# Pacing the indirect embedding gathers on the GpSimd queue

A Trainium2 kernel in raw Bass, reviewed for correctness before it was run.

## The reference

~~~python
import numpy as np
import jax
import jax.numpy as jnp
def _softmax(x, axis=-1):
    return jax.nn.softmax(x, axis=axis)
def _gelu(x):
    return jax.nn.gelu(x, approximate=True)
def _silu(x):
    return jax.nn.silu(x)
def _sigmoid(x):
    return jax.nn.sigmoid(x)
def _layernorm(x, axis=-1, eps=1e-05):
    m = jnp.mean(x, axis=axis, keepdims=True)
    v = jnp.var(x, axis=axis, keepdims=True)
    return (x - m) / jnp.sqrt(v + eps)
def _scatter_add(tgt, idx, src, axis=0):
    return tgt.at[idx].add(src)
def _segment_sum(src, seg, n):
    return jax.ops.segment_sum(src, seg, n)
kernel_name = 'mk_dlrm_tower_d1_rec_r8_5bc315'
def setup_inputs(seed: int=0):
    np.random.seed(seed)
    _w = jnp.asarray
    def _rec_inputs():
        import jax
        import jax.numpy as jnp
        _tk = jax.random.key(seed)
        ids = jnp.stack([jax.random.randint(jax.random.fold_in(_tk, 200 + f), (512,), 0, v, jnp.int32) for f, v in enumerate([12500, 1000, 1250, 12500, 125000, 1250, 12500, 12500, 1250, 1000, 1000, 1000, 1250, 1250, 1250, 1000, 1250, 12500, 1250, 1250, 1250, 1000, 1000, 1250, 1250, 1000])], axis=1)
        tbl_0 = 0.05 * jax.random.normal(jax.random.fold_in(_tk, 500 + 0), (12500, 128), jnp.float32)
        tbl_1 = 0.05 * jax.random.normal(jax.random.fold_in(_tk, 500 + 1), (1000, 128), jnp.float32)
        tbl_2 = 0.05 * jax.random.normal(jax.random.fold_in(_tk, 500 + 2), (1250, 128), jnp.float32)
        tbl_3 = 0.05 * jax.random.normal(jax.random.fold_in(_tk, 500 + 3), (12500, 128), jnp.float32)
        tbl_4 = 0.05 * jax.random.normal(jax.random.fold_in(_tk, 500 + 4), (125000, 128), jnp.float32)
        tbl_5 = 0.05 * jax.random.normal(jax.random.fold_in(_tk, 500 + 5), (1250, 128), jnp.float32)
        tbl_6 = 0.05 * jax.random.normal(jax.random.fold_in(_tk, 500 + 6), (12500, 128), jnp.float32)
        tbl_7 = 0.05 * jax.random.normal(jax.random.fold_in(_tk, 500 + 7), (12500, 128), jnp.float32)
        tbl_8 = 0.05 * jax.random.normal(jax.random.fold_in(_tk, 500 + 8), (1250, 128), jnp.float32)
        tbl_9 = 0.05 * jax.random.normal(jax.random.fold_in(_tk, 500 + 9), (1000, 128), jnp.float32)
        tbl_10 = 0.05 * jax.random.normal(jax.random.fold_in(_tk, 500 + 10), (1000, 128), jnp.float32)
        tbl_11 = 0.05 * jax.random.normal(jax.random.fold_in(_tk, 500 + 11), (1000, 128), jnp.float32)
        tbl_12 = 0.05 * jax.random.normal(jax.random.fold_in(_tk, 500 + 12), (1250, 128), jnp.float32)
        tbl_13 = 0.05 * jax.random.normal(jax.random.fold_in(_tk, 500 + 13), (1250, 128), jnp.float32)
        tbl_14 = 0.05 * jax.random.normal(jax.random.fold_in(_tk, 500 + 14), (1250, 128), jnp.float32)
        tbl_15 = 0.05 * jax.random.normal(jax.random.fold_in(_tk, 500 + 15), (1000, 128), jnp.float32)
        tbl_16 = 0.05 * jax.random.normal(jax.random.fold_in(_tk, 500 + 16), (1250, 128), jnp.float32)
        tbl_17 = 0.05 * jax.random.normal(jax.random.fold_in(_tk, 500 + 17), (12500, 128), jnp.float32)
        tbl_18 = 0.05 * jax.random.normal(jax.random.fold_in(_tk, 500 + 18), (1250, 128), jnp.float32)
        tbl_19 = 0.05 * jax.random.normal(jax.random.fold_in(_tk, 500 + 19), (1250, 128), jnp.float32)
        tbl_20 = 0.05 * jax.random.normal(jax.random.fold_in(_tk, 500 + 20), (1250, 128), jnp.float32)
        tbl_21 = 0.05 * jax.random.normal(jax.random.fold_in(_tk, 500 + 21), (1000, 128), jnp.float32)
        tbl_22 = 0.05 * jax.random.normal(jax.random.fold_in(_tk, 500 + 22), (1000, 128), jnp.float32)
        tbl_23 = 0.05 * jax.random.normal(jax.random.fold_in(_tk, 500 + 23), (1250, 128), jnp.float32)
        tbl_24 = 0.05 * jax.random.normal(jax.random.fold_in(_tk, 500 + 24), (1250, 128), jnp.float32)
        tbl_25 = 0.05 * jax.random.normal(jax.random.fold_in(_tk, 500 + 25), (1000, 128), jnp.float32)
        _rk = jax.random.fold_in(_tk, 7)
        r_dense_features = -0.000520686 + 1.00062 * jax.random.normal(jax.random.fold_in(_rk, 101), (512, 128), jnp.float32)
        W_top1 = 0.0405887 * jax.random.normal(jax.random.fold_in(_tk, 801), (607, 512), jnp.float32)
        W_top2 = 0.0441942 * jax.random.normal(jax.random.fold_in(_tk, 802), (512, 256), jnp.float32)
        W_top3 = 0.0625 * jax.random.normal(jax.random.fold_in(_tk, 803), (256, 1), jnp.float32)
        b_top1 = jnp.zeros((512,), jnp.float32)
        b_top2 = jnp.zeros((256,), jnp.float32)
        return (r_dense_features, ids, tbl_0, tbl_1, tbl_2, tbl_3, tbl_4, tbl_5, tbl_6, tbl_7, tbl_8, tbl_9, tbl_10, tbl_11, tbl_12, tbl_13, tbl_14, tbl_15, tbl_16, tbl_17, tbl_18, tbl_19, tbl_20, tbl_21, tbl_22, tbl_23, tbl_24, tbl_25, W_top1, b_top1, W_top2, b_top2, W_top3)
    r_dense_features, ids, tbl_0, tbl_1, tbl_2, tbl_3, tbl_4, tbl_5, tbl_6, tbl_7, tbl_8, tbl_9, tbl_10, tbl_11, tbl_12, tbl_13, tbl_14, tbl_15, tbl_16, tbl_17, tbl_18, tbl_19, tbl_20, tbl_21, tbl_22, tbl_23, tbl_24, tbl_25, W_top1, b_top1, W_top2, b_top2, W_top3 = _rec_inputs()
    def _L0_rec_setup():
        import jax, jax.numpy as jnp
        import numpy as np
        NUM_SPARSE = 26
        EMBED_DIM = 128
        BATCH = 2048
        key = jax.random.key(seed)
        k1, k2 = jax.random.split(key)
        dense_features = jax.random.normal(k1, (BATCH, EMBED_DIM), dtype=jnp.float32)
        sparse_features = jax.random.normal(k2, (BATCH, NUM_SPARSE, EMBED_DIM), dtype=jnp.float32)
        return {'dense_features': dense_features, 'sparse_features': sparse_features}
    _L0_rec_all = _L0_rec_setup()
    _L0_rec_in = {k: v for k, v in _L0_rec_all.items() if k in ()}
    del _L0_rec_all
    return {'r_dense_features': r_dense_features, 'ids': ids, 'tbl_0': tbl_0, 'tbl_1': tbl_1, 'tbl_2': tbl_2, 'tbl_3': tbl_3, 'tbl_4': tbl_4, 'tbl_5': tbl_5, 'tbl_6': tbl_6, 'tbl_7': tbl_7, 'tbl_8': tbl_8, 'tbl_9': tbl_9, 'tbl_10': tbl_10, 'tbl_11': tbl_11, 'tbl_12': tbl_12, 'tbl_13': tbl_13, 'tbl_14': tbl_14, 'tbl_15': tbl_15, 'tbl_16': tbl_16, 'tbl_17': tbl_17, 'tbl_18': tbl_18, 'tbl_19': tbl_19, 'tbl_20': tbl_20, 'tbl_21': tbl_21, 'tbl_22': tbl_22, 'tbl_23': tbl_23, 'tbl_24': tbl_24, 'tbl_25': tbl_25, 'W_top1': W_top1, 'b_top1': b_top1, 'W_top2': W_top2, 'b_top2': b_top2, 'W_top3': W_top3}
def reference(r_dense_features, ids, tbl_0, tbl_1, tbl_2, tbl_3, tbl_4, tbl_5, tbl_6, tbl_7, tbl_8, tbl_9, tbl_10, tbl_11, tbl_12, tbl_13, tbl_14, tbl_15, tbl_16, tbl_17, tbl_18, tbl_19, tbl_20, tbl_21, tbl_22, tbl_23, tbl_24, tbl_25, W_top1, b_top1, W_top2, b_top2, W_top3):
    import jax
    import jax.numpy as jnp
    def _L0_rec_ref(dense_features, sparse_features):
        import jax, jax.numpy as jnp
        import numpy as np
        NUM_SPARSE = 26
        EMBED_DIM = 128
        BATCH = 2048
        F = NUM_SPARSE + 1
        combined = jnp.concatenate([dense_features[:, None, :], sparse_features], axis=1)
        interactions = jnp.einsum('bfd,bgd->bfg', combined, combined)
        iu, ju = jnp.triu_indices(F, k=1)
        interactions_flat = interactions[:, iu, ju]
        return jnp.concatenate([dense_features, interactions_flat], axis=1)
    e = jnp.stack([tbl_0[ids[:, 0]], tbl_1[ids[:, 1]], tbl_2[ids[:, 2]], tbl_3[ids[:, 3]], tbl_4[ids[:, 4]], tbl_5[ids[:, 5]], tbl_6[ids[:, 6]], tbl_7[ids[:, 7]], tbl_8[ids[:, 8]], tbl_9[ids[:, 9]], tbl_10[ids[:, 10]], tbl_11[ids[:, 11]], tbl_12[ids[:, 12]], tbl_13[ids[:, 13]], tbl_14[ids[:, 14]], tbl_15[ids[:, 15]], tbl_16[ids[:, 16]], tbl_17[ids[:, 17]], tbl_18[ids[:, 18]], tbl_19[ids[:, 19]], tbl_20[ids[:, 20]], tbl_21[ids[:, 21]], tbl_22[ids[:, 22]], tbl_23[ids[:, 23]], tbl_24[ids[:, 24]], tbl_25[ids[:, 25]]], axis=1)
    z = _L0_rec_ref(r_dense_features, e)
    z = z.reshape(z.shape[0], -1)
    h = jnp.concatenate([z, r_dense_features], axis=1)
    h = jnp.maximum(h @ W_top1 + b_top1, 0.0)
    h = jnp.maximum(h @ W_top2 + b_top2, 0.0)
    y = h @ W_top3
    return y
_drawn_inputs = setup_inputs
def setup_inputs(seed=0):
    import zlib
    import numpy as np
    out = dict(_drawn_inputs(seed))
    spreads = {'b_top1': (0.0, 0.1), 'b_top2': (0.0, 0.1)}
    factors = {}
    for name, (base, spread) in spreads.items():
        noise = np.random.default_rng([zlib.crc32(name.encode()), seed]).standard_normal(out[name].shape)
        drawn = base * np.exp(spread * noise) if base else spread * noise
        out[name] = jnp.asarray(drawn.astype(out[name].dtype))
    for name, factor in factors.items():
        out[name] = (out[name] * factor).astype(out[name].dtype)
    return out
~~~

## The kernel before

This version passed the check below.

~~~python
import concourse.bass as bass
from concourse import mybir
from contextlib import ExitStack
F32 = mybir.dt.float32
F32R = mybir.dt.float32r
I32 = mybir.dt.int32
ACT = mybir.ActivationFunctionType
ALU = mybir.AluOpType
P = 128
B = 512
TILES = B // P
ROWS = [12500, 1000, 1250, 12500, 125000, 1250, 12500, 12500, 1250, 1000, 1000, 1000, 1250,
        1250, 1250, 1000, 1250, 12500, 1250, 1250, 1250, 1000, 1000, 1250, 1250, 1000]
NTAB = len(ROWS)
NF = NTAB + 1
SLOTS = 32
ONE_HOT = [1, 9, 10, 11, 2, 15, 5, 21, 22, 25]
GATHERED = [f for f in range(NTAB) if f not in ONE_HOT]
KP = P
CHUNKS = [-(-ROWS[f] // P) for f in ONE_HOT]
MAXC = max(CHUNKS)
CHUNK0 = [sum(CHUNKS[:i]) for i in range(len(ONE_HOT) + 1)]
NOH, NG = len(ONE_HOT), len(GATHERED)
SLOT_FEATURE = [0] + [f + 1 for f in GATHERED] + [f + 1 for f in ONE_HOT]
GROUP, GROUPS_AHEAD = 4, 5
GROUPS = [list(range(a, min(a + GROUP, NG))) for a in range(0, NG, GROUP)]
NGR = len(GROUPS)
NG_COL = NF
QUADS = P // 32
Q = P // QUADS
CHUNK_Q = 8
NCH = Q // CHUNK_Q
FLAT_W = NF - 1
FLAT = NF * FLAT_W
BAND = 14
BAND_ROWS = NF
NBAND = BAND_ROWS * BAND
KT, KR = 3, 9 * BAND
ONE_AT = NBAND - BAND
assert KT * KR == NBAND and BAND_ROWS * NF - BAND < FLAT + BAND
def band_pair(n):
    if n >= ONE_AT:
        return (NF - 1, n - ONE_AT - 1) if n > ONE_AT else None
    row, e = divmod(n, BAND)
    return divmod(NF * (row + 1) - BAND + e, FLAT_W)
HALVES, HB = 2, B // 2
H1, H2 = 512, 256
N1, N2 = H1 // P, H2 // P
K1 = KT + 1
OH_RING, IDS_RING = 8, 4
WARM_UP = 9
def pair_rows_of_w1():
    rows, seen = [], set()
    for k in range(KT):
        for pair in [band_pair(n) for n in range(k * KR, (k + 1) * KR)] + [None] * (P - KR):
            row = None
            if pair and pair[0] != pair[1]:
                i, j = sorted(SLOT_FEATURE[s] for s in pair)
                if (i, j) not in seen:
                    seen.add((i, j))
                    row = P + i * NF - i * (i + 1) // 2 + (j - i - 1)
            rows.append(row)
    assert len(seen) == NF * (NF - 1) // 2
    return rows
BIAS_ROW = ONE_AT // KR * P + ONE_AT % KR
ACT_CHUNK = [(i, c) for i in range(NOH) for c in ((4, 8) if CHUNKS[i] > 8 else (5,))]
DVE_CHUNK = [(i, c) for i in range(NOH) for c in range(CHUNKS[i]) if (i, c) not in ACT_CHUNK]
def chunks_made(chunks, i):
    return len([k for k in chunks if k[0] <= i])
PIECES = [[(0, 4), (4, CHUNKS[0])]] + [[(0, c)] for c in CHUNKS[1:]]
def pieces_split(i, c=None):
    return sum(len(p) for p in PIECES[:i]) + len([p for p in PIECES[i] if c is None or p[0] <= c])
ALL_GROUPS = [(t, g) for t in range(TILES) for g in range(NGR)]
FIRST_TABLE = 1
EARLY = ALL_GROUPS[:NOH - FIRST_TABLE]
REST = {t: [(t, g) for g in range(NGR) if (t, g) not in EARLY] for t in range(TILES)}
AFTER_TABLES = [g for t in range(TILES) for g in REST[t]]
assert len(AFTER_TABLES) == 7
BESIDE_GRAM = {0: [None, None, AFTER_TABLES[0], None], 1: [None, AFTER_TABLES[1], None, None],
               2: [AFTER_TABLES[3], None, None, AFTER_TABLES[4]], 3: []}
AFTER_DENSE, AFTER_LAYER2, LAST_GROUPS = AFTER_TABLES[2:3], AFTER_TABLES[5:6], AFTER_TABLES[6:]
def looks(ks):
    return [("group", *k) for k in ks if k]
LOOK_ORDER = [("dense",)] + looks(EARLY) + looks(BESIDE_GRAM[0]) + looks(BESIDE_GRAM[1])
LOOK_ORDER += [("turn", 0)] + looks(AFTER_DENSE) + [("turn", 1)] + looks(BESIDE_GRAM[2])
LOOK_ORDER += [("layer2", 0, n) for n in range(N2)] + looks(AFTER_LAYER2) + [("turn", 2)] + looks(LAST_GROUPS)
LOOK_ORDER += [("turn", 3)] + [("layer2", 1, n) for n in range(N2)]
LOOK = {what: n for n, what in enumerate(LOOK_ORDER)}
assert FIRST_TABLE == 1 and all(("group", *k) in LOOK for k in ALL_GROUPS)
def look_on_act(what):
    return what[0] == "layer2" or (what[0] == "group" and what[2] % 2 == 1)
LOOK_ACT = [w for w in LOOK_ORDER if look_on_act(w)]
LOOK_DVE = [w for w in LOOK_ORDER if not look_on_act(w)]
LATE_ORDER = [("table", i) for i in range(NOH)]
for _h in range(HALVES):
    LATE_ORDER += [("layer1", _h, 0), ("layer1", _h, 1), ("layer3", _h)]
LATE = {what: n for n, what in enumerate(LATE_ORDER)}
def late_on_act(what):
    return what[0] == "table"
LATE_ACT = [w for w in LATE_ORDER if late_on_act(w)]
LATE_DVE = [w for w in LATE_ORDER if not late_on_act(w)]
ROWS_OUT = 3 * 32 + NF
def build(nc, dense, ids_rows, ids_bcast, tables, padded, w1, w2, b2, w3, out):
    with ExitStack() as ctx:
        def sb(name, shape, dt=F32):
            return ctx.enter_context(nc.sbuf_tensor(name, shape, dt))
        def sem(name):
            return ctx.enter_context(nc.semaphore(name))
        idx = sb("idx", [P, TILES, NTAB], I32)
        ids = sb("ids", [P, IDS_RING, B], I32)
        row0 = {c: sb(f"row_of_partition_{c}", [P, c]) for c in sorted(set(CHUNKS))}
        x_rows = sb("x_rows", [P, TILES, P])
        e_rows = sb("e_rows", [P, GROUPS_AHEAD, GROUP, P])
        table = sb("table", [P, 2, MAXC, P])
        table_hi = sb("table_hi", [P, 2, MAXC, P], F32R)
        table_lo = sb("table_lo", [P, 2, MAXC, P], F32R)
        onehot = sb("onehot", [P, OH_RING, B], F32R)
        distance = sb("distance", [P, 2, B])
        eT = sb("eT", [P, B, SLOTS])
        x_hi = sb("x_hi", [P, B], F32R)
        x_lo = sb("x_lo", [P, B], F32R)
        dots = sb("dots", [P, 2, NG_COL, Q])
        flip = sb("flip", [P, NG_COL, Q])
        flat = sb("flat", [P, NF - BAND + NF * (BAND_ROWS - 1)])
        band = sb("band", [P, 2, NBAND])
        pT_hi = sb("pT_hi", [P, KT, HB], F32R)
        pT_lo = sb("pT_lo", [P, KT, HB], F32R)
        w1_raw = sb("w1_raw", [P, K1 + 1, H1])
        w1_hi = sb("w1_hi", [P, K1, H1], F32R)
        w1_lo = table_lo[:, :, :, :].rearrange("p a c d -> p (a c d)")[:, 0:K1 * H1].rearrange(
            "p (k n) -> p k n", n=H1)
        w2_raw = sb("w2_raw", [P, N1, H2])
        w2_hi = sb("w2_hi", [P, N1, H2], F32R)
        w2_lo = onehot[:, 4:6, :].rearrange("p a (k n) -> p (a k) n", n=H2)
        w3_sb = sb("w3_sb", [P, N2])
        b2_sb = sb("b2_sb", [P, N2])
        h1_hi = onehot[:, 0:2, :].rearrange("p a (k b) -> p (a k) b", b=HB)
        h1_lo = onehot[:, 2:4, :].rearrange("p a (k b) -> p (a k) b", b=HB)
        h2 = sb("h2", [P, N2, HB])
        y = sb("y", [1, B])
        ident = sb("ident", [P, P])
        one_col = sb("one_col", [P, P])
        look = ctx.enter_context(nc.psum_tensor("look", [P, 2, B], F32))
        gram = ctx.enter_context(nc.psum_tensor("gram", [P, 2, CHUNK_Q, P], F32))
        late = ctx.enter_context(nc.psum_tensor("late", [P, 2, B], F32))
        idx_in = sem("idx_in")
        ids_in = [sem(f"ids_in{k}") for k in range(IDS_RING)]
        table0_in = [sem(f"table0_in{k}") for k in range(2)]
        table_in = [sem(f"table_in{k}") for k in range(2)]
        x_in = sem("x_in")
        w_in = sem("w_in")
        rows_in = [[sem(f"rows_in{t}_{g}") for g in range(NGR)] for t in range(TILES)]
        y_out = sem("y_out")
        ident_ready = sem("ident_ready")
        row0_ready = sem("row0_ready")
        pads_ready = sem("pads_ready")
        hi_ready = sem("hi_ready")
        lo_ready = sem("lo_ready")
        distance_ready = sem("distance_ready")
        dots_zero = sem("dots_zero")
        flip_ready = sem("flip_ready")
        flat_ready = sem("flat_ready")
        band_ready = sem("band_ready")
        band_one = sem("band_one")
        act_warm = sem("act_warm")
        onehot_act = sem("onehot_act")
        onehot_dve = sem("onehot_dve")
        onehot_used = sem("onehot_used")
        look_full = sem("look_full")
        look_act = sem("look_act")
        look_dve = sem("look_dve")
        x_hi_ready = sem("x_hi_ready")
        w_sum = sem("w_sum")
        w_hi = sem("w_hi")
        w_lo = sem("w_lo")
        gram_full = sem("gram_full")
        dots_act = sem("dots_act")
        dots_dve = sem("dots_dve")
        late_full = sem("late_full")
        late_act = sem("late_act")
        late_dve = sem("late_dve")
        pT_hi_ready = sem("pT_hi_ready")
        h1_hi_ready = sem("h1_hi_ready")
        block = ctx.enter_context(nc.Block())
        def wait_look_done(eng, what):
            if look_on_act(what):
                eng.wait_ge(look_act, LOOK_ACT.index(what) + 1)
            else:
                eng.wait_ge(look_dve, LOOK_DVE.index(what) + 1)
        def wait_look_full(eng, what):
            eng.wait_ge(look_full, LOOK[what] + 1)
        def wait_late_done(eng, what):
            if late_on_act(what):
                eng.wait_ge(late_act, LATE_ACT.index(what) + 1)
            else:
                eng.wait_ge(late_dve, LATE_DVE.index(what) + 1)
        def wait_late_full(eng, what):
            eng.wait_ge(late_full, LATE[what] + 1)
        def wait_onehot_free(eng, free):
            if free < 0:
                return
            k = max(a for a in range(NOH) if CHUNK0[a] <= free)
            if free == CHUNK0[k + 1] - 1:
                wait_late_full(eng, ("table", k))
            else:
                eng.wait_ge(onehot_used, free + 1 - k)
        @block.sync
        def _(sp):
            def load_table(i):
                c = CHUNKS[i]
                if i >= 2:
                    sp.wait_ge(lo_ready, pieces_split(i - 2))
                sp.dma_start(table[0:KP, i % 2, 0:c, :],
                             padded[i].rearrange("(p c) d -> p c d", c=c)).then_inc(table_in[i % 2], 16)
            def load_ids(i):
                if i >= IDS_RING:
                    sp.wait_ge(onehot_dve, chunks_made(DVE_CHUNK, i - IDS_RING))
                    sp.wait_ge(onehot_act, chunks_made(ACT_CHUNK, i - IDS_RING))
                sp.dma_start(ids[:, i % IDS_RING, :], ids_bcast[ONE_HOT[i]:ONE_HOT[i] + 1, :].to_broadcast([P, B])
                             ).then_inc(ids_in[i % IDS_RING], 16)
            load_ids(0)
            for k, (a, c) in enumerate(PIECES[0]):
                sp.dma_start(table[0:KP, 0, a:c, :], padded[0].rearrange(
                    "(p c) d -> p c d", c=CHUNKS[0])[:, a:c, :]).then_inc(table0_in[k], 16)
            load_ids(1)
            load_table(1)
            sp.dma_start(x_rows[:, :, :], dense.rearrange("(t p) d -> p t d", p=P)).then_inc(x_in, 16)
            load_ids(2)
            load_ids(3)
            for i in range(2, NOH):
                load_table(i)
                if i + 2 < NOH:
                    load_ids(i + 2)
                if i == NOH - 1:
                    sp.dma_start(w1_raw[:, :, :], w1).then_inc(w_in, 16)
                    sp.dma_start(w2_raw[:, :, :], w2).then_inc(w_in, 16)
                    sp.dma_start(b2_sb[:, :], b2).then_inc(w_in, 16)
                    sp.dma_start(w3_sb[:, :], w3).then_inc(w_in, 16)
            wait_late_done(sp, ("layer3", HALVES - 1))
            sp.dma_start(out, y[:, :]).then_inc(y_out, 16)
            sp.wait_ge(y_out, 16)
        @block.gpsimd
        def _(pool):
            for c in sorted(row0):
                pool.iota(row0[c][:, :], pattern=[[1, c]], base=0, channel_multiplier=c,
                          allow_small_or_imprecise_dtypes=True).then_inc(row0_ready, 1)
            pool.memset(one_col[:, :], 1.0).then_inc(ident_ready, 1)
            pool.wait_ge(ident_ready, 1)
            pool.affine_select(out=ident[:, :], in_=one_col[:, :], compare_op=ALU.is_equal, fill=0.0,
                               base=0, pattern=[[-1, P]], channel_multiplier=1).then_inc(ident_ready, 1)
            pool.wait_ge(idx_in, 16)
            for t, g in ALL_GROUPS:
                n = t * NGR + g
                if n >= GROUPS_AHEAD:
                    wait_look_full(pool, ("group", *ALL_GROUPS[n - GROUPS_AHEAD]))
                for s in GROUPS[g]:
                    f = GATHERED[s]
                    pool.indirect_dma_start(
                        out=e_rows[:, n % GROUPS_AHEAD, s % GROUP, :], out_offset=None, in_=tables[f][:, :],
                        in_offset=bass.IndirectOffsetOnAxis(ap=idx[:, t, f:f + 1], axis=0)
                    ).then_inc(rows_in[t][g], 16)
        eT_flat = eT[:, :, :].rearrange("d b s -> d (b s)")
        @block.tensor
        def _(pe):
            def look_bank(what):
                n = LOOK[what]
                if n >= 2:
                    wait_look_done(pe, LOOK_ORDER[n - 2])
                return look[:, n % 2, :]
            def late_bank(what):
                n = LATE[what]
                if n >= 2:
                    wait_late_done(pe, LATE_ORDER[n - 2])
                return late[:, n % 2, :]
            def turn_dense():
                pe.wait_ge(ident_ready, 2)
                pe.wait_ge(x_in, 16)
                bank = look_bank(("dense",))
                for t in range(TILES):
                    last = pe.transpose(bank[:, t * P:(t + 1) * P], x_rows[:, t, :], ident[:, :])
                last.then_inc(look_full, 1)
            def one_hot_product(i):
                bank = late_bank(("table", i))
                for c in range(CHUNKS[i]):
                    if c in [a for a, _ in PIECES[i]]:
                        pe.wait_ge(hi_ready, pieces_split(i, c))
                        pe.wait_ge(lo_ready, pieces_split(i, c))
                    if (i, c) in ACT_CHUNK:
                        pe.wait_ge(onehot_act, ACT_CHUNK.index((i, c)) + 1)
                    else:
                        pe.wait_ge(onehot_dve, DVE_CHUNK.index((i, c)) + 1)
                    hot = onehot[0:KP, (CHUNK0[i] + c) % OH_RING, :]
                    pe.matmul(bank, table_hi[0:KP, i % 2, c, :], hot, start=c == 0, stop=False)
                    last = pe.matmul(bank, table_lo[0:KP, i % 2, c, :], hot, start=False, stop=c == CHUNKS[i] - 1)
                    if c < CHUNKS[i] - 1:
                        last.then_inc(onehot_used, 1)
                last.then_inc(late_full, 1)
            def turn_group(t, g):
                bank = look_bank(("group", t, g))
                pe.wait_ge(rows_in[t][g], 16 * len(GROUPS[g]))
                for k, s in enumerate(GROUPS[g]):
                    last = pe.transpose(bank[:, k * P:(k + 1) * P], e_rows[:, (t * NGR + g) % GROUPS_AHEAD, k, :], ident[:, :])
                last.then_inc(look_full, 1)
            def gram_tile(t):
                upto = LOOK["group", t, NGR - 1]
                if t == 0:
                    wait_late_done(pe, ("table", NOH - 1))
                    pe.wait_ge(pads_ready, 1)
                pe.wait_ge(look_act, len([w for w in LOOK_ACT if LOOK[w] <= upto]))
                pe.wait_ge(look_dve, len([w for w in LOOK_DVE if LOOK[w] <= upto]))
                for c in range(NCH):
                    n = t * NCH + c
                    if n >= 2:
                        pe.wait_ge(dots_act, n - 1)
                        pe.wait_ge(dots_dve, n - 1)
                    for q in range(CHUNK_Q):
                        b = t * P + (c * CHUNK_Q + q) * QUADS
                        last = pe.matmul(gram[0:ROWS_OUT, n % 2, q, 0:QUADS * NG_COL],
                                         eT_flat[:, b * SLOTS:b * SLOTS + ROWS_OUT],
                                         eT[:, b:b + QUADS, 0:NG_COL], start=True, stop=True)
                    last.then_inc(gram_full, 1)
                    if c < len(BESIDE_GRAM[t]) and BESIDE_GRAM[t][c]:
                        turn_group(*BESIDE_GRAM[t][c])
            def turn_pairs(t):
                bank = look_bank(("turn", t))
                pe.wait_ge(band_ready, 2 * (t + 1))
                for k in range(KT):
                    last = pe.transpose(bank[0:KR, k * P:(k + 1) * P], band[:, t % 2, k * KR:(k + 1) * KR], ident[:, :])
                last.then_inc(look_full, 1)
            def layer1_out(bank, n):
                return bank[:, (n % 2) * HB:(n % 2 + 1) * HB]
            def layer1_dense(h):
                if h == 0:
                    pe.wait_ge(w_hi, K1)
                    pe.wait_ge(w_lo, K1)
                cols = slice(h * HB, (h + 1) * HB)
                for i in range(2):
                    bank = late_bank(("layer1", h, i))
                    for n in (2 * i, 2 * i + 1):
                        o, rows = layer1_out(bank, n), slice(n * P, (n + 1) * P)
                        pe.matmul(o, w1_hi[:, KT, rows], x_hi[:, cols], start=n % 2 == 0, stop=False,
                                  skip_group_check=True)
                        pe.matmul(o, w1_lo[:, KT, rows], x_hi[:, cols], start=False, stop=False,
                                  skip_group_check=True)
                        pe.matmul(o, w1_hi[:, KT, rows], x_lo[:, cols], start=False, stop=False,
                                  skip_group_check=True)
            def layer1_pairs(h):
                def products(i, weights, pairs, last_of_bank):
                    bank = late[:, LATE["layer1", h, i] % 2, :]
                    for n in (2 * i, 2 * i + 1):
                        rows = slice(n * P, (n + 1) * P)
                        for k in range(KT):
                            for w in weights:
                                last = pe.matmul(layer1_out(bank, n), w[0:KR, k, rows], pairs[0:KR, k, :], start=False,
                                                 stop=last_of_bank and k == KT - 1, skip_group_check=True)
                    return last
                for i in range(2):
                    if i == 0:
                        pe.wait_ge(pT_hi_ready, 2 * (h + 1))
                    products(i, (w1_hi, w1_lo), pT_hi, False)
                    if i == 0:
                        wait_look_done(pe, ("turn", 2 * h + 1))
                    products(i, (w1_hi,), pT_lo, True).then_inc(late_full, 1)
            def layer2(h):
                if h == 0:
                    pe.wait_ge(w_hi, K1 + N1)
                    pe.wait_ge(w_lo, K1 + N1)
                banks = [look_bank(("layer2", h, n)) for n in range(N2)]
                def step(n, k):
                    o = banks[n][:, 0:HB]
                    rows = slice(n * P, (n + 1) * P)
                    pe.matmul(o, w2_hi[:, k, rows], h1_hi[:, k, :], start=k == 0, stop=False)
                    pe.matmul(o, w2_hi[:, k, rows], h1_lo[:, k, :], start=False, stop=False)
                    return pe.matmul(o, w2_lo[:, k, rows], h1_hi[:, k, :], start=False, stop=k == N1 - 1)
                wait_late_done(pe, ("layer1", h, 0))
                for n in range(N2):
                    for k in (0, 1):
                        step(n, k)
                wait_late_done(pe, ("layer1", h, 1))
                for n in range(N2):
                    for k in (2, 3):
                        last = step(n, k)
                    last.then_inc(look_full, 1)
            def layer3(h):
                bank = late_bank(("layer3", h))
                for k in range(N2):
                    wait_look_done(pe, ("layer2", h, k))
                    last = pe.matmul(bank[0:1, 0:HB], w3_sb[:, k:k + 1], h2[:, k, :], start=k == 0, stop=k == N2 - 1)
                last.then_inc(late_full, 1)
            def groups(ks):
                for k in ks:
                    turn_group(*k)
            pe.wait_ge(ident_ready, 2)
            for _ in range(WARM_UP):
                pe.matmul(gram[:, 0, 0, :], ident[:, :], ident[:, :], start=True, stop=True)
            for i in range(NOH):
                one_hot_product(i)
                if i >= FIRST_TABLE:
                    turn_group(*EARLY[i - FIRST_TABLE])
                else:
                    turn_dense()
            gram_tile(0)
            gram_tile(1)
            turn_pairs(0)
            layer1_dense(0)
            groups(AFTER_DENSE)
            turn_pairs(1)
            layer1_pairs(0)
            gram_tile(2)
            layer2(0)
            groups(AFTER_LAYER2)
            turn_pairs(2)
            layer3(0)
            layer1_dense(1)
            groups(LAST_GROUPS)
            gram_tile(3)
            turn_pairs(3)
            layer1_pairs(1)
            layer2(1)
            layer3(1)
        def group_copy(eng, copy, t, g, done):
            what = ("group", t, g)
            n = len(GROUPS[g])
            wait_look_full(eng, what)
            s = 1 + GROUPS[g][0]
            copy(eT[:, t * P:(t + 1) * P, s:s + n],
                 look[:, LOOK[what] % 2, 0:n * P].rearrange("d (f b) -> d b f", f=n)).then_inc(done, 1)
        def dots_copy(copy, t, c, j):
            n = t * NCH + c
            rows = slice(32 * j, min(32 * j + 32, ROWS_OUT))
            q0 = c * CHUNK_Q
            return copy(dots[rows, t % 2, :, q0:q0 + CHUNK_Q],
                        gram[rows, n % 2, :, j * NG_COL:(j + 1) * NG_COL].rearrange("f q g -> f g q"))
        def turned(t):
            cols = slice(t % 2 * P, (t % 2 + 1) * P)
            src = look[0:KR, LOOK["turn", t] % 2, 0:KT * P].rearrange("p (k j q) -> p k j q", k=KT, j=QUADS)
            return [src] + [x[0:KR, :, cols].rearrange("p k (q j) -> p k j q", j=QUADS) for x in (pT_hi, pT_lo)]
        def w_piece(k):
            if k < K1:
                return w1_raw[:, k, :], w1_hi[:, k, :], w1_lo[:, k, :]
            return w2_raw[:, k - K1, :], w2_hi[:, k - K1, :], w2_lo[:, k - K1, :]
        @block.scalar
        def _(act):
            def copy(dst, src):
                return act.activation(dst, src, ACT.Copy)
            def split_hi(i):
                if i >= 2:
                    wait_late_full(act, ("table", i - 2))
                for k, (a, c) in enumerate(PIECES[i]):
                    if i == 0:
                        act.wait_ge(table0_in[k], 16)
                    else:
                        act.wait_ge(table_in[i % 2], 16 * (i // 2 + i % 2))
                    copy(table_hi[0:KP, i % 2, a:c, :], table[0:KP, i % 2, a:c, :]).then_inc(hi_ready, 1)
            def one_hot(i, c):
                n = ACT_CHUNK.index((i, c))
                free = CHUNK0[i] + c - OH_RING
                act.activation(distance[0:KP, n % 2, :], ids[0:KP, i % IDS_RING, :], ACT.Abs,
                               bias=row0[CHUNKS[i]][0:KP, c:c + 1], scale=-1.0).then_inc(distance_ready, 1)
                wait_onehot_free(act, free)
                act.wait_ge(distance_ready, n + 1)
                act.activation(onehot[0:KP, (free + OH_RING) % OH_RING, :], distance[0:KP, n % 2, :], ACT.Relu,
                               bias=1.0, scale=-1.0).then_inc(onehot_act, 1)
            def table_copy(i):
                wait_late_full(act, ("table", i))
                copy(eT[:, :, 1 + NG + i], late[:, LATE["table", i] % 2, :]).then_inc(late_act, 1)
            act.dma_start(idx[:, :, :], ids_rows).then_inc(idx_in, 16)
            act.wait_ge(band_one, 1)
            copy(distance[0:1, 0, 0:1], band[0:1, 0, ONE_AT:ONE_AT + 1]).then_inc(act_warm, 1)
            act.wait_ge(row0_ready, len(row0))
            split_hi(0)
            def groups(ks):
                for k in ks:
                    if look_on_act(("group", *k)):
                        group_copy(act, copy, *k, look_act)
            def one_hots(i):
                act.wait_ge(ids_in[i % IDS_RING], 16 * (i // IDS_RING + 1))
                for a, c in ACT_CHUNK:
                    if a == i:
                        one_hot(i, c)
            act.wait_ge(act_warm, 1)
            one_hots(0)
            for i in range(NOH):
                if i + 1 < NOH:
                    split_hi(i + 1)
                if i == 1:
                    wait_look_full(act, ("dense",))
                    bank = look[:, LOOK["dense",] % 2, :]
                    copy(eT[:, :, 0], bank)
                    copy(x_hi[:, :], bank).then_inc(x_hi_ready, 1)
                if i >= 1:
                    table_copy(i - 1)
                if i - 1 >= FIRST_TABLE:
                    groups([EARLY[i - 1 - FIRST_TABLE]])
                if i + 1 < NOH:
                    one_hots(i + 1)
            table_copy(NOH - 1)
            groups(EARLY[-1:])
            act.wait_ge(w_in, 16 * 4)
            act.wait_ge(w_sum, 1)
            def dots_tile(t):
                if t >= 2:
                    act.wait_ge(flip_ready, t - 1)
                for c in range(NCH):
                    act.wait_ge(gram_full, t * NCH + c + 1)
                    dots_copy(copy, t, c, 0)
                    dots_copy(copy, t, c, 1).then_inc(dots_act, 1)
                    groups([k for k in BESIDE_GRAM[t][c:c + 1] if k])
                    if t < 2:
                        raw, hi, _ = w_piece(t * NCH + c)
                        copy(hi, raw).then_inc(w_hi, 1)
            def turn_hi(t):
                if t == 2:
                    wait_late_full(act, ("layer1", 0, 1))
                wait_look_full(act, ("turn", t))
                src, hi, _ = turned(t)
                copy(hi, src).then_inc(pT_hi_ready, 1)
            def h1_split(h):
                if h:
                    wait_look_full(act, ("layer2", h - 1, N2 - 1))
                for i in range(2):
                    wait_late_full(act, ("layer1", h, i))
                    act.activation(h1_hi[:, 2 * i:2 * i + 2, :], late[:, LATE["layer1", h, i] % 2, :].rearrange(
                        "n (k b) -> n k b", k=2), ACT.Relu).then_inc(h1_hi_ready, 1)
            def h2_relu(h):
                if h:
                    wait_late_full(act, ("layer3", h - 1))
                for n in range(N2):
                    wait_look_full(act, ("layer2", h, n))
                    act.activation(h2[:, n, :], look[:, LOOK["layer2", h, n] % 2, 0:HB],
                                   ACT.Relu, bias=b2_sb[:, n:n + 1]).then_inc(look_act, 1)
            dots_tile(0)
            dots_tile(1)
            turn_hi(0)
            groups(AFTER_DENSE)
            turn_hi(1)
            h1_split(0)
            dots_tile(2)
            h2_relu(0)
            groups(AFTER_LAYER2)
            turn_hi(2)
            groups(LAST_GROUPS)
            dots_tile(3)
            turn_hi(3)
            h1_split(1)
            h2_relu(1)
        @block.vector
        def _(dve):
            copy = dve.tensor_copy
            def split_lo(i):
                for a, c in PIECES[i]:
                    dve.wait_ge(hi_ready, pieces_split(i, a))
                    dve.tensor_tensor(table_lo[0:KP, i % 2, a:c, :], table[0:KP, i % 2, a:c, :],
                                      table_hi[0:KP, i % 2, a:c, :].bitcast(F32), ALU.subtract
                                      ).then_inc(lo_ready, 1)
            def one_hot(i, c):
                n = CHUNK0[i] + c
                wait_onehot_free(dve, n - OH_RING)
                dve.tensor_scalar(onehot[0:KP, n % OH_RING, :], ids[0:KP, i % IDS_RING, :],
                                  row0[CHUNKS[i]][0:KP, c:c + 1], None, ALU.is_equal).then_inc(onehot_dve, 1)
            dve.memset(band[:, :, ONE_AT:ONE_AT + 1], 1.0).then_inc(band_one, 1)
            dve.memset(eT[:, :, NF:SLOTS], 0.0).then_inc(pads_ready, 1)
            dve.wait_ge(row0_ready, len(row0))
            def groups(ks):
                for k in ks:
                    if not look_on_act(("group", *k)):
                        group_copy(dve, copy, *k, look_dve)
            def one_hots(i, mine):
                for c in mine:
                    one_hot(i, c)
            mine = [c for a, c in DVE_CHUNK if a == 0]
            dve.wait_ge(ids_in[0], 16)
            one_hots(0, mine[:2])
            split_lo(0)
            one_hots(0, mine[2:])
            for i in range(NOH):
                if i + 1 < NOH:
                    split_lo(i + 1)
                    dve.wait_ge(ids_in[(i + 1) % IDS_RING], 16 * ((i + 1) // IDS_RING + 1))
                    one_hots(i + 1, [c for a, c in DVE_CHUNK if a == i + 1])
                if i == 1:
                    dve.wait_ge(x_hi_ready, 1)
                    dve.tensor_tensor(x_lo[:, :], look[:, LOOK["dense",] % 2, :], x_hi[:, :].bitcast(F32),
                                      ALU.subtract).then_inc(look_dve, 1)
                if i == 2:
                    dve.memset(dots[3 * 32:, :, :, :], 0.0).then_inc(dots_zero, 1)
                if i - 1 >= FIRST_TABLE:
                    groups([EARLY[i - 1 - FIRST_TABLE]])
            dve.wait_ge(w_in, 16 * 4)
            dve.tensor_tensor(w1_raw[:, KT, :], w1_raw[:, KT, :], w1_raw[:, KT + 1, :], ALU.add
                              ).then_inc(w_sum, 1)
            groups(EARLY[-1:])
            def dots_tile(t):
                if t == 0:
                    dve.wait_ge(dots_zero, 1)
                for c in range(NCH):
                    dve.wait_ge(gram_full, t * NCH + c + 1)
                    dots_copy(copy, t, c, 2)
                    dots_copy(copy, t, c, 3).then_inc(dots_dve, 1)
                    groups([k for k in BESIDE_GRAM[t][c:c + 1] if k])
                    if t < 2:
                        raw, hi, lo = w_piece(t * NCH + c)
                        dve.wait_ge(w_hi, t * NCH + c + 1)
                        dve.tensor_tensor(lo, raw, hi.bitcast(F32), ALU.subtract).then_inc(w_lo, 1)
            def flip_tile(t):
                if t >= 2:
                    wait_look_full(dve, ("turn", t - 2))
                dve.wait_ge(dots_act, (t + 1) * NCH)
                dve.wait_ge(dots_dve, (t + 1) * NCH)
                dve.transpose(flip[:, :, :], dots[:, t % 2, :, :]).then_inc(flip_ready, 1)
                dve.wait_ge(flip_ready, t + 1)
                copy(flat[:, 0:FLAT].rearrange("p (g f) -> p g f", f=FLAT_W), flip[:, :, 0:FLAT_W]).then_inc(flat_ready, 1)
                copy(band[:, t % 2, ONE_AT + 1:], flip[:, NF - 1, 0:BAND - 1]).then_inc(band_ready, 1)
                dve.wait_ge(flat_ready, t + 1)
                copy(band[:, t % 2, 0:ONE_AT].rearrange("p (g e) -> p g e", e=BAND),
                     flat[:, NF - BAND:].rearrange("p (g e) -> p g e", e=NF)[:, :, 0:BAND]).then_inc(band_ready, 1)
            def turn_lo(t):
                dve.wait_ge(pT_hi_ready, t + 1)
                src, hi, lo = turned(t)
                dve.tensor_tensor(lo, src, hi.bitcast(F32), ALU.subtract).then_inc(look_dve, 1)
            def h1_rest(h):
                for i in range(2):
                    dve.wait_ge(h1_hi_ready, 2 * h + i + 1)
                    rows = slice(2 * i, 2 * i + 2)
                    dve.scalar_tensor_tensor(out=h1_lo[:, rows, :],
                                             in0=late[:, LATE["layer1", h, i] % 2, :].rearrange(
                                                 "n (k b) -> n k b", k=2),
                                             scalar=0.0, in1=h1_hi[:, rows, :].bitcast(F32),
                                             op0=ALU.max, op1=ALU.subtract).then_inc(late_dve, 1)
            def y_copy(h):
                wait_late_full(dve, ("layer3", h))
                copy(y[0:1, h * HB:(h + 1) * HB], late[0:1, LATE["layer3", h] % 2, 0:HB]).then_inc(late_dve, 1)
            dots_tile(0)
            flip_tile(0)
            dots_tile(1)
            flip_tile(1)
            turn_lo(0)
            groups(AFTER_DENSE)
            turn_lo(1)
            h1_rest(0)
            dots_tile(2)
            flip_tile(2)
            groups(AFTER_LAYER2)
            turn_lo(2)
            y_copy(0)
            groups(LAST_GROUPS)
            dots_tile(3)
            flip_tile(3)
            turn_lo(3)
            h1_rest(1)
            y_copy(1)
def kernel(**inputs):
    import numpy as np
    import concourse.bacc as bacc
    from concourse.bass_utils import run_bass_kernel_spmd
    ids = np.ascontiguousarray(inputs["ids"])
    w1 = np.ascontiguousarray(inputs["W_top1"])
    npairs = NF * (NF - 1) // 2
    w1_rows = np.zeros(((K1 + 1) * P, H1), w1.dtype)
    w1_rows[BIAS_ROW] = inputs["b_top1"]
    for n, r in enumerate(pair_rows_of_w1()):
        if r is not None:
            w1_rows[n] = w1[r]
    w1_rows[KT * P:K1 * P] = w1[0:P]
    w1_rows[K1 * P:] = w1[P + npairs:]
    arrays = {
        "dense": np.ascontiguousarray(inputs["r_dense_features"]),
        "ids_rows": np.ascontiguousarray(ids.reshape(TILES, P, NTAB).transpose(1, 0, 2)),
        "ids_bcast": np.ascontiguousarray(ids.T),
        "w1": np.ascontiguousarray(w1_rows.reshape(K1 + 1, P, H1).transpose(1, 0, 2)),
        "w2": np.ascontiguousarray(np.asarray(inputs["W_top2"]).reshape(N1, P, H2).transpose(1, 0, 2)),
        "b2": np.ascontiguousarray(np.asarray(inputs["b_top2"]).reshape(N2, P).T),
        "w3": np.ascontiguousarray(np.asarray(inputs["W_top3"]).reshape(N2, P).T),
    }
    for f in GATHERED:
        arrays[f"tbl_{f}"] = np.ascontiguousarray(inputs[f"tbl_{f}"])
    for f, c in zip(ONE_HOT, CHUNKS):
        rows = np.asarray(inputs[f"tbl_{f}"])
        arrays[f"tbl_{f}"] = np.zeros((P * c, P), rows.dtype)
        arrays[f"tbl_{f}"][:ROWS[f]] = rows
    nc = bacc.Bacc("TRN2", target_bir_lowering=False, num_devices=1)
    ap = {name: nc.dram_tensor(f"in_{name}", a.shape, mybir.dt.from_np(a.dtype), kind="ExternalInput").ap()
          for name, a in arrays.items()}
    out = nc.dram_tensor("out_y", (1, B), F32, kind="ExternalOutput").ap()
    build(nc, ap["dense"], ap["ids_rows"], ap["ids_bcast"], {f: ap[f"tbl_{f}"] for f in GATHERED},
          [ap[f"tbl_{f}"] for f in ONE_HOT], ap["w1"], ap["w2"], ap["b2"], ap["w3"], out)
    r = run_bass_kernel_spmd(nc, [{f"in_{name}": a for name, a in arrays.items()}], core_ids=[0])
    return r.results[0]["out_y"].reshape(B, 1)
~~~

## The change

From the ninth gather group on, the GpSimd queue limits how many indirect row gathers are outstanding, so the late gathers do not crowd the 16 DMA engines all at once. Before issuing each gather it waits until the gather two places earlier has landed. It reads that from the per-group `rows_in` semaphores the kernel already keeps, so no new semaphore or buffer is needed. The data path and the arithmetic are unchanged.

~~~diff
--- before.py
+++ after.py
@@ -22,8 +22,9 @@
 CHUNK0 = [sum(CHUNKS[:i]) for i in range(len(ONE_HOT) + 1)]
 NOH, NG = len(ONE_HOT), len(GATHERED)
 SLOT_FEATURE = [0] + [f + 1 for f in GATHERED] + [f + 1 for f in ONE_HOT]
 GROUP, GROUPS_AHEAD = 4, 5
+PACED_FROM, IN_FLIGHT = 8, 2
 GROUPS = [list(range(a, min(a + GROUP, NG))) for a in range(0, NG, GROUP)]
 NGR = len(GROUPS)
 NG_COL = NF
 QUADS = P // 32
@@ -252,10 +253,13 @@
             for t, g in ALL_GROUPS:
                 n = t * NGR + g
                 if n >= GROUPS_AHEAD:
                     wait_look_full(pool, ("group", *ALL_GROUPS[n - GROUPS_AHEAD]))
-                for s in GROUPS[g]:
+                for k, s in enumerate(GROUPS[g]):
                     f = GATHERED[s]
+                    if n >= PACED_FROM:
+                        landed = n * GROUP + k - IN_FLIGHT
+                        pool.wait_ge(rows_in[landed // GROUP // NGR][landed // GROUP % NGR], 16 * (landed % GROUP + 1))
                     pool.indirect_dma_start(
                         out=e_rows[:, n % GROUPS_AHEAD, s % GROUP, :], out_offset=None, in_=tables[f][:, :],
                         in_offset=bass.IndirectOffsetOnAxis(ap=idx[:, t, f:f + 1], axis=0)
                     ).then_inc(rows_in[t][g], 16)
~~~

## The check

The check is the build for the chip, then a run in the instruction-level simulator with its race detector on. The run must end, and the outputs must be finite and agree with the reference within bounds. The ways it can end:

A. it passes
B. a data race: two accesses to the same memory (SBUF, PSUM or DRAM) that nothing orders, a PSUM bank conflict among them
C. a semaphore race: a wait that different increments can meet, or an increment or clear that is not ordered with a wait and can change what the wait sees
D. deadlock or hang: instructions wait on each other for ever, whether the build finds the cycle, the simulator stops, or the run times out
E. NaN or inf turns up in an output or on the way
F. wrong values: finite, but they differ from the reference by more than the check allows
G. a read of memory that was never written or still holds another tile's data, or an access out of bounds
H. the build refuses the kernel: no space, an operand or instruction that the hardware rules do not allow, or a check of the builder such as low-precision accumulation
I. the chip stops the program with an error

## The review, before the run

**Index arithmetic.** `NG` is 26 − 10 = 16 and `GROUP` is 4, so `NGR` is 4, every group has exactly four members, and `ALL_GROUPS` has 16 entries. `n * GROUP + k` is therefore a true serial number of gathers. The first paced gather (n=8, k=0) gives `landed` = 30, which is `rows_in[1][3]` with target 48. The last gives 61, which is `rows_in[3][3]` with target 32. All indices are in range, and the new `k` shadows nothing.

**Deadlock.** Every paced wait names gathers already issued on the same queue. Four gathers bring a semaphore to 64, and no target exceeds that. The older wait `wait_look_full(pool, ("group", *ALL_GROUPS[n - GROUPS_AHEAD]))` is untouched. PE needs group n−5 only, and all of that group's gathers precede the wait. No cycle appears.

**Buffers.** `e_rows[:, n % GROUPS_AHEAD, ...]` is reused only after the turn of group n−5 has signalled `look_full`. PE reads it only after `pe.wait_ge(rows_in[t][g], 16 * len(GROUPS[g]))`, which is the full 64. `idx` is covered by `idx_in`. The change adds no access, so data ordering, PSUM banks, shapes and numerics stay as in the passing version.

**Semaphore meaning.** This is the doubtful place. All four gathers of a group do `.then_inc(rows_in[t][g], 16)` on one semaphore. Before the change, every wait on it was for the total, which only one state can satisfy. The new waits ask for 16, 32 and 48 as well.

- n=8, k=0 waits for `rows_in[1][3] >= 48`. Gathers 28, 29, 30 and 31 were all issued by the unpaced part. Any three complete gathers, or partial counts of all four, reach 48, so the wait does not establish that gather 30 landed.
- n=8, k=1 waits for 64 on the same semaphore. That is the total, so it is sound.
- n=8, k=2 waits for `rows_in[2][0] >= 16` with gathers 32 and 33 both issued. The wait for 64 just before it covers group 7 only. Either gather, or a mixture, meets 16.
- n=8, k=3 waits for 32 with gathers 32, 33 and 34 issued. Any two meet it.
- n=9, k=0 waits for 48 with gathers 32 to 35 issued, and again any three meet it.

The pattern repeats for each later group. With `IN_FLIGHT` = 2, the gather after `landed` is always outstanding at the wait. It shares the semaphore unless `landed % GROUP` is 3.

Sharing one queue does not rescue this. The Trainium skill's page "DMA: Bandwidth & Descriptors" says a DMA's increments come from engines that finish independently. It also says two DMAs in flight on one semaphore can fill a wait meant for the first, and it prescribes one semaphore per in-flight slot.

The rest of the kernel has no such ambiguous wait. `table0_in` has a semaphore per piece. `table_in` alternates by parity, with `sp.wait_ge(lo_ready, pieces_split(i - 2))` before reuse. `w_in` is waited only at `16 * 4`.

An early release here would damage no data, because the pacing protects no buffer. Outputs would be right and the run would end. The check runs a race detector, though, and an ambiguous wait is a fault in the synchronisation itself. The main way to pass is that the detector treats gathers of one queue as completing in order.

**Least trust:** `pool.wait_ge(rows_in[landed // GROUP // NGR][landed // GROUP % NGR], 16 * (landed % GROUP + 1))`.

Chances: A 25%, B 2%, C 68%, D 2%, E 0.5%, F 0.5%, G 0.5%, H 1%, I 0.5%.

Forecast: C

## The result

The version failed with a semaphore race.

~~~text
SemaphoreRace: Pool (I-211) waits for semaphore $118 rows_in1_3 >= 48, which can be met by Pool (I-198) (incremented it to 16), Pool (I-201) (incremented it to 32), Pool (I-204) (incremented it to 48) and also by Pool (I-201) (incremented it to 32), Pool (I-204) (incremented it to 48), Pool (I-207) (incremented it to 64): on hardware the wait may pass after either.
~~~

## The repair

A later version passed the same check. Against the failing version:

~~~diff
--- before.py
+++ after.py
@@ -151,6 +151,7 @@
         x_in = sem("x_in")
         w_in = sem("w_in")
         rows_in = [[sem(f"rows_in{t}_{g}") for g in range(NGR)] for t in range(TILES)]
+        row_in = {(n, k): sem(f"row_in{n}_{k}") for n in range(PACED_FROM, TILES * NGR) for k in range(GROUP)}
         y_out = sem("y_out")
         ident_ready = sem("ident_ready")
         row0_ready = sem("row0_ready")
@@ -256,13 +257,13 @@
                     wait_look_full(pool, ("group", *ALL_GROUPS[n - GROUPS_AHEAD]))
                 for k, s in enumerate(GROUPS[g]):
                     f = GATHERED[s]
-                    if n >= PACED_FROM:
-                        landed = n * GROUP + k - IN_FLIGHT
-                        pool.wait_ge(rows_in[landed // GROUP // NGR][landed // GROUP % NGR], 16 * (landed % GROUP + 1))
+                    landed = divmod(n * GROUP + k - IN_FLIGHT, GROUP)
+                    if landed in row_in:
+                        pool.wait_ge(row_in[landed], 16)
                     pool.indirect_dma_start(
                         out=e_rows[:, n % GROUPS_AHEAD, s % GROUP, :], out_offset=None, in_=tables[f][:, :],
                         in_offset=bass.IndirectOffsetOnAxis(ap=idx[:, t, f:f + 1], axis=0)
-                    ).then_inc(rows_in[t][g], 16)
+                    ).then_inc(row_in.get((n, k), rows_in[t][g]), 16)
         eT_flat = eT[:, :, :].rearrange("d b s -> d (b s)")
         @block.tensor
         def _(pe):
@@ -301,7 +302,12 @@
                 last.then_inc(late_full, 1)
             def turn_group(t, g):
                 bank = look_bank(("group", t, g))
-                pe.wait_ge(rows_in[t][g], 16 * len(GROUPS[g]))
+                n = t * NGR + g
+                if n < PACED_FROM:
+                    pe.wait_ge(rows_in[t][g], 16 * len(GROUPS[g]))
+                else:
+                    for k in range(GROUP):
+                        pe.wait_ge(row_in[n, k], 16)
                 for k, s in enumerate(GROUPS[g]):
                     last = pe.transpose(bank[:, k * P:(k + 1) * P], e_rows[:, (t * NGR + g) % GROUPS_AHEAD, k, :], ident[:, :])
                 last.then_inc(look_full, 1)
~~~

## Which parts matter

Each of these was run through the same check:

- only the part of the repair at lines 154 to 154 (from `y_out = sem("y_out")`) of the failing version: failed with a semaphore race, as before
- the repair without its part at lines 259 to 261 (from `if n >= PACED_FROM:`) of the failing version: failed with a semaphore race, as before
- the repair without its part at lines 265 to 265 (from `).then_inc(rows_in[t][g], 16)`) of the failing version: deadlocked ("DeadlockException: Deadlock detected! / simulate(): machine quiescent with 18 timeline(s) still parked — deadlock: /   core 0 I-1249: parked on SemWait { wait: SyncWait { sync_type: semaphore, id: 182, ant_name: Some("gram_full"), wait_mode: sem_ge_imm, wait_value: Some(1), wait_reg: None }, receive_overhead_ns: 8 }")
- the repair without its part at lines 304 to 304 (from `pe.wait_ge(rows_in[t][g], 16 * len(GROUPS[g]))`) of the failing version: deadlocked ("DeadlockException: Deadlock detected! / simulate(): machine quiescent with 26 timeline(s) still parked — deadlock: /   core 0 I-1225: parked on SemWait { wait: SyncWait { sync_type: semaphore, id: 182, ant_name: Some("gram_full"), wait_mode: sem_ge_imm, wait_value: Some(1), wait_reg: None }, receive_overhead_ns: 8 }")

## Why

**The fault.** Three lines make it together. Each gather of a group ends with `).then_inc(rows_in[t][g], 16)`, so four gathers raise one semaphore. The change computes `landed = n * GROUP + k - IN_FLIGHT`. It then waits with `pool.wait_ge(rows_in[landed // GROUP // NGR][landed // GROUP % NGR], 16 * (landed % GROUP + 1))`. The code reads 16, 32 or 48 as "the first one, two or three gathers landed". The semaphore only adds up increments and does not record who made them.

**The message, counted out.** `NGR` is 4 and every group has four gathers. The first paced trip is n=8, k=0, so `landed` is 30. That selects `rows_in[1][3]` with target 16 × (30 % 4 + 1) = 48, and no other trip waits for 48 on that semaphore.

Its only incrementers are the four gathers of group (1, 3), that is n=7. They are the I-198, I-201, I-204 and I-207 of the message. All four precede the wait on the Pool queue, and nothing waits for any of them in between.

Three times 16 is 48. The first three gathers meet the wait, and so do the last three. Those are the two triples the message prints, and both hold I-204. By the same count I-198, I-201 and I-207 also reach 48, so the wait does not prove that gather 30 (I-204) has landed. The target 64 at k=1 is the total and is unambiguous.

By the same arithmetic the later targets 16, 32 and 48 are ambiguous too. The tool printed only this one, so no run shows the others alone.

**The repair.** It gives each gather from n=8 on its own semaphore `row_in[n, k]` and waits for 16 on it. One gather raises it once, and 16 is the full count, so only that gather can meet the wait. This is a cure, not a silenced check.

The reported wait itself is dropped rather than replaced. For n=8, k=0 and k=1, `landed` becomes (7, 2) and (7, 3), which `if landed in row_in` rejects. Pacing now starts at n=8, k=2.

**What the runs decide.**

- The declaration alone changes nothing: same failure.
- Without the new wait the semaphore race remains. Group 7 still shares `rows_in[1][3]` and the wait for 48 on it is still there, so splitting the later groups cannot help it.
- Without the new increment the kernel deadlocks, because nothing ever raises `row_in`. On Pool the first such wait is at n=8, k=2. On PE, `turn_group` of group (2, 0) is the last of `EARLY` and stands before `gram_tile(0)`. PE waits there for an increment nobody makes, so `gram_full` never reaches 1. ACT's `dots_tile(0)` waits for that value, which agrees with the printed `gram_full` wait.
- Without the new PE wait the kernel also deadlocks. PE, at the same place before `gram_tile(0)`, waits for `rows_in[2][0]` to reach 64, while those gathers now raise `row_in`. Again ACT waits after it for `gram_full`.

So the new wait and the per-gather increment remove the fault, and the declaration and the PE wait keep the counts consistent. The lines on `e_rows`, `idx` and `wait_look_full` have no part in it.

**Not settled.** No run shows whether the pacing helps speed, or how often a wait would pass early on a chip.

## On a chip

On a chip the wait could pass before the intended gather had landed: the Trainium skill's page "DMA: Bandwidth & Descriptors" says an intermediate semaphore value does not tell which bytes have arrived, and that, of two DMAs in flight on one semaphore, the later can fill the count waited for on the earlier. By the code, the harm would stay with the pacing and not reach the values, since PE still waits for the total of 64 and reuse of `e_rows` is held by `wait_look_full`. No chip run is shown.

## The review in hindsight

The review forecast C and was right, and the wait it trusted least is the one the tool reported. The deciding step was to list, for each new target, which gathers had already been issued onto the same semaphore: "n=8, k=0 waits for `rows_in[1][3] >= 48`" with gathers 28 to 31 all issued, so "any three complete gathers" reach it. The message prints two of those triples.

It also separated the total of 64, which it called sound, from the partial targets, and noted that no buffer depends on the pacing. That kept it from choosing a data race or wrong values.

Its main doubt, that the detector might treat gathers of one queue as completing in order, was fair to leave open. The run shows that it does not. No real flaw stands out.

## What to carry to other kernels

When a change adds a wait on an existing DMA semaphore, list every DMA, from any queue, that may have raised it by then and ask whether a different subset, or partial counts of several, reaches the same value. When nothing waits for any of the DMAs in between, the value of a shared semaphore below the total of everything that may have been issued to it does not say which DMA has landed. To learn that one particular DMA of several in flight has landed without waiting for the total, give it its own semaphore, even when all the DMAs leave from one queue. When a semaphore is split this way, move the increments and every consumer's wait together: leaving out the new increment or PE's new wait here turned the race into a deadlock, and leaving out Pool's new wait left the race in place.
